# Moving the last batch's final layer norm onto one engine, and reordering the router and bias steps of the steady loop

A Trainium2 kernel in raw Bass, reviewed for correctness before it was run.

## The reference

~~~python
import numpy as np
import jax
import jax.numpy as jnp
def _softmax(x, axis=-1):
    return jax.nn.softmax(x, axis=axis)
def _gelu(x):
    return jax.nn.gelu(x, approximate=True)
def _silu(x):
    return jax.nn.silu(x)
def _sigmoid(x):
    return jax.nn.sigmoid(x)
def _layernorm(x, axis=-1, eps=1e-05):
    m = jnp.mean(x, axis=axis, keepdims=True)
    v = jnp.var(x, axis=axis, keepdims=True)
    return (x - m) / jnp.sqrt(v + eps)
def _scatter_add(tgt, idx, src, axis=0):
    return tgt.at[idx].add(src)
def _segment_sum(src, seg, n):
    return jax.ops.segment_sum(src, seg, n)
kernel_name = 'mk_seq_postln_d1_jaxref_r8_97cdf3'
def setup_inputs(seed: int=0):
    np.random.seed(seed)
    _w = jnp.asarray
    def _L0_attn_setup():
        import jax, jax.numpy as jnp
        import numpy as np
        D = 128
        B, L = (4, 1024)
        EPS = 1e-06
        key = jax.random.key(seed)
        ks = jax.random.split(key, 5)
        scale = 0.02
        X = jax.random.normal(ks[0], (B, L, D), dtype=jnp.float32)
        Wq = jax.random.normal(ks[1], (D, D), dtype=jnp.float32) * scale
        Wk = jax.random.normal(ks[2], (D, D), dtype=jnp.float32) * scale
        Wv = jax.random.normal(ks[3], (D, D), dtype=jnp.float32) * scale
        Wc = jax.random.normal(ks[4], (D, D), dtype=jnp.float32) * scale
        return {'X': X, 'Wq': Wq, 'Wk': Wk, 'Wv': Wv, 'Wc': Wc}
    _L0_attn_in = _L0_attn_setup()
    def _L0_ffn_setup():
        import jax, jax.numpy as jnp
        import numpy as np
        B, S, D, F, E, TOP_K = (4, 256, 128, 512, 8, 2)
        LN_EPS = 1e-05
        key = jax.random.key(seed)
        ks = jax.random.split(key, 4)
        sc = lambda fan_in: 1.0 / np.sqrt(fan_in)
        return {'x': jax.random.normal(ks[0], (B, S, D), jnp.float32), 'W1': jax.random.normal(ks[1], (E, D, F), jnp.float32) * sc(D), 'b1': jnp.zeros((E, F), jnp.float32), 'W2': jax.random.normal(ks[2], (E, F, D), jnp.float32) * sc(F), 'b2': jnp.zeros((E, D), jnp.float32), 'Wr': jax.random.normal(ks[3], (D, E), jnp.float32) * sc(D), 'br': jnp.zeros((E,), jnp.float32), 'gamma': jnp.ones((D,), jnp.float32), 'beta': jnp.zeros((D,), jnp.float32)}
    _L0_ffn_in = _L0_ffn_setup()
    _d = {'L0_attn_X': _L0_attn_in['X'], 'L0_attn_Wq': _L0_attn_in['Wq'], 'L0_attn_Wk': _L0_attn_in['Wk'], 'L0_attn_Wv': _L0_attn_in['Wv'], 'L0_attn_Wc': _L0_attn_in['Wc'], 'L0_ffn_W1': _L0_ffn_in['W1'], 'L0_ffn_b1': _L0_ffn_in['b1'], 'L0_ffn_W2': _L0_ffn_in['W2'], 'L0_ffn_b2': _L0_ffn_in['b2'], 'L0_ffn_Wr': _L0_ffn_in['Wr'], 'L0_ffn_br': _L0_ffn_in['br'], 'L0_ffn_gamma': _L0_ffn_in['gamma'], 'L0_ffn_beta': _L0_ffn_in['beta']}
    _x0 = _d['L0_attn_X']
    _d['L0_attn_X'] = jax.random.normal(jax.random.fold_in(jax.random.key(seed), 1), (8, 256, 128), dtype=_x0.dtype)
    del _x0
    return _d
def reference(L0_attn_X, L0_attn_Wq, L0_attn_Wk, L0_attn_Wv, L0_attn_Wc, L0_ffn_W1, L0_ffn_b1, L0_ffn_W2, L0_ffn_b2, L0_ffn_Wr, L0_ffn_br, L0_ffn_gamma, L0_ffn_beta):
    def _L0_attn_ref(X, Wq, Wk, Wv, Wc):
        import jax, jax.numpy as jnp
        import numpy as np
        D = 128
        B, L = (4, 1024)
        EPS = 1e-06
        V = jnp.einsum('bld,de->ble', X, Wv)
        K = jnp.exp(jnp.einsum('bld,de->ble', X, Wk))
        K_factor = jnp.cumsum(K, axis=1) + EPS
        S = jnp.cumsum(K * V, axis=1) / K_factor
        Q = jax.nn.sigmoid(jnp.einsum('bld,de->ble', X, Wq))
        O = S * Q
        return jnp.einsum('bld,de->ble', O, Wc)
    def _L0_ffn_ref(x, W1, b1, W2, b2, Wr, br, gamma, beta):
        import jax, jax.numpy as jnp
        import numpy as np
        B, S, D, F, E, TOP_K = (4, 256, 128, 512, 8, 2)
        LN_EPS = 1e-05
        b, s, d = x.shape
        e = Wr.shape[1]
        rw = jax.nn.softmax(x.mean(axis=1) @ Wr + br, axis=-1)
        x_flat = x.reshape(-1, d)
        rw_tok = jnp.repeat(rw, s, axis=0)
        tk_w, tk_i = jax.lax.top_k(rw_tok, TOP_K)
        tk_w = jax.nn.softmax(tk_w, axis=-1)
        h = jax.nn.gelu(jnp.einsum('nd,edf->enf', x_flat, W1) + b1[:, None, :], approximate=False)
        expert_out = jnp.einsum('enf,efd->end', h, W2) + b2[:, None, :]
        onehot = jax.nn.one_hot(tk_i, e, dtype=x.dtype)
        cw = jnp.einsum('nk,nke->ne', tk_w, onehot)
        out = jnp.einsum('ne,end->nd', cw, expert_out).reshape(b, s, d)
        y = out + x
        mu = y.mean(axis=-1, keepdims=True)
        var = y.var(axis=-1, keepdims=True)
        return (y - mu) / jnp.sqrt(var + LN_EPS) * gamma + beta
    x = L0_attn_X
    x = _layernorm(x + _L0_attn_ref(x, L0_attn_Wq, L0_attn_Wk, L0_attn_Wv, L0_attn_Wc), axis=-1)
    x = _layernorm(x + _L0_ffn_ref(x, L0_ffn_W1, L0_ffn_b1, L0_ffn_W2, L0_ffn_b2, L0_ffn_Wr, L0_ffn_br, L0_ffn_gamma, L0_ffn_beta), axis=-1)
    return x
_drawn_inputs = setup_inputs
def setup_inputs(seed=0):
    import zlib
    import numpy as np
    out = dict(_drawn_inputs(seed))
    spreads = {'L0_ffn_b1': (0.0, 0.341),
     'L0_ffn_b2': (0.0, 0.278),
     'L0_ffn_br': (0.0, 0.1),
     'L0_ffn_gamma': (1.0, 0.2),
     'L0_ffn_beta': (0.0, 0.1)}
    factors = {'L0_attn_Wq': 8.0, 'L0_attn_Wk': 8.0, 'L0_attn_Wv': 8.0, 'L0_attn_Wc': 8.0}
    for name, (base, spread) in spreads.items():
        noise = np.random.default_rng([zlib.crc32(name.encode()), seed]).standard_normal(out[name].shape)
        drawn = base * np.exp(spread * noise) if base else spread * noise
        out[name] = jnp.asarray(drawn.astype(out[name].dtype))
    for name, factor in factors.items():
        out[name] = (out[name] * factor).astype(out[name].dtype)
    return out
~~~

## The kernel before

This version passed the check below.

~~~python
import concourse.bass as bass
from concourse import mybir
from contextlib import ExitStack
F32 = mybir.dt.float32
U32 = mybir.dt.uint32
ALU = mybir.AluOpType
ACT = mybir.ActivationFunctionType
AX = mybir.AxisListType
ATTN_EPS = 1e-6
LN_EPS = 1e-5
TOP_K = 2
def attention_free_moe_block(nc, xt_d, x_d, wkvqc_d, w1b_d, w2_d, b2_d, wr_d, rows_d, ident_d, out_d):
    B, S, D = x_d.shape
    E = w1b_d.shape[0]
    NF = w2_d.shape[2] // D
    F = NF * D
    NT = S // 128
    GB = 512 // S
    G, GS = B // GB, GB * S
    WARM = 3
    WARM_AGAIN = 5
    R = 4
    assert D == 128 and S == 256 and B % 2 == 0 and B >= 4
    with ExitStack() as ctx:
        def sb(name, shape, dt=F32):
            return ctx.enter_context(nc.sbuf_tensor(name, shape, dt))
        def psum(name, shape, dt=F32):
            return ctx.enter_context(nc.psum_tensor(name, shape, dt))
        def sem(name):
            return ctx.enter_context(nc.semaphore(name))
        xt = sb("xt", [D, B * S])
        x_tok = sb("x_tok", [128, B * NT, D])
        wkvqc = sb("wkvqc", [D, 4 * D])
        wc_half = sb("wc_half", [D, D])
        wr = sb("wr", [D, E])
        rows = sb("rows", [128, E + 2 * D])
        ident = sb("ident", [128, 128])
        ones = sb("ones", [128, S])
        gelu_warm = sb("gelu_warm", [128, 1])
        neg_half = sb("neg_half", [128, NT])
        br_row = rows[:, 0:E]
        gamma_row = rows[:, E:E + D]
        beta_row = rows[:, E + D:E + 2 * D]
        k_exp = sb("k_exp", [D, B * S])
        v_sb = sb("v_sb", [D, B * S])
        q_tanh = sb("q_tanh", [D, B * S])
        k_sum = [sb(f"k_sum{p}", [D, S]) for p in range(R)]
        k_inv = [sb(f"k_inv{p}", [D, S]) for p in range(R)]
        kv = [sb(f"kv{p}", [D, S]) for p in range(R)]
        kv_sum = [sb(f"kv_sum{p}", [D, S]) for p in range(R)]
        kv_gate = [sb(f"kv_gate{p}", [D, S]) for p in range(R)]
        o_t = [sb(f"o_t{p}", [D, S]) for p in range(R)]
        res1 = [sb(f"res1_{p}", [128, NT, D]) for p in range(R)]
        x1 = [sb(f"x1_{p}", [128, NT, D]) for p in range(R)]
        x1_t = [sb(f"x1_t{p}", [D, S]) for p in range(R)]
        x1_sum = [sb(f"x1_sum{p}", [D, 1]) for p in range(R)]
        logits = [sb(f"logits{p}", [128, E]) for p in range(R)]
        top = [sb(f"top{p}", [128, E]) for p in range(R)]
        top_i = [sb(f"top_i{p}", [128, E], U32) for p in range(R)]
        top_d = [sb(f"top_d{p}", [128, E]) for p in range(R)]
        th8 = [sb(f"th8_{p}", [128, E]) for p in range(R)]
        den8 = [sb(f"den8_{p}", [128, E]) for p in range(R)]
        inv8 = [sb(f"inv8_{p}", [128, E]) for p in range(R)]
        exp8 = [sb(f"exp8_{p}", [128, E]) for p in range(R)]
        sum8 = [sb(f"sum8_{p}", [128, 1]) for p in range(R)]
        isum8 = [sb(f"isum8_{p}", [128, 1]) for p in range(R)]
        dp = [sb(f"dp{p}", [128, 1]) for p in range(R)]
        th2 = [sb(f"th2_{p}", [128, 1]) for p in range(R)]
        w_top = [sb(f"w_top{p}", [128, TOP_K]) for p in range(R)]
        w1b = [sb(f"w1b{s}", [D, F + NF]) for s in range(R * TOP_K)]
        w2 = [sb(f"w2_{s}", [128, NF, D]) for s in range(R * TOP_K)]
        b2 = [sb(f"b2_{s}", [128, D]) for s in range(R * TOP_K)]
        h_t = [sb(f"h_t{k}", [128, NF, S]) for k in range(TOP_K)]
        b2w = [sb(f"b2w{k}", [128, D]) for k in range(TOP_K)]
        b2c = sb("b2c", [128, D])
        x1_b2 = [sb(f"x1_b2_{p}", [128, NT, D]) for p in range(R)]
        x1_beta = [sb(f"x1_beta{p}", [128, NT, D]) for p in range(R)]
        y0 = sb("y0", [128, NT, D])
        y = [sb(f"y_{p}", [128, NT, D]) for p in range(2)]
        z = sb("z", [128, NT, D])
        zg = sb("zg", [128, NT, D])
        u = [sb(f"u_{p}", [128, NT, D]) for p in range(2)]
        fin = [sb(f"fin{p}", [128, NT, D]) for p in range(2)]
        stats = [[sb(f"stats{n}_{p}", [128, NT, 6]) for p in range(R)] for n in range(3)]
        mv = [[sb(f"mv{n}_{p}", [128, NT, 2]) for p in range(R)] for n in range(3)]
        var_eps = [[sb(f"var_eps{n}_{p}", [128, NT]) for p in range(R)] for n in range(3)]
        neg_mean = [[sb(f"neg_mean{n}_{p}", [128, NT]) for p in range(R)] for n in range(3)]
        rstd = [[sb(f"rstd{n}_{p}", [128, NT]) for p in range(R)] for n in range(3)]
        shift = [[sb(f"shift{n}_{p}", [128, NT]) for p in range(R)] for n in range(3)]
        bank = [psum(f"bank{n}", [128, 512]) for n in range(8)]
        kvq_ps = [bank[0:3], bank[5:8]]
        first_k_ps = [bank[3][:, 0:S], bank[0][:, 0:S]]
        warm_ps = bank[2][:, 0:S]
        attn_ps = bank[3][:, 0:S]
        x1t_ps = bank[4][:, 0:S]
        logit_ps = bank[4][:, S:S + E]
        h_ps = [bank[0:2], bank[5:7]]
        out_ps = [bank[2], bank[7]]
        in_k = sem("in_k")
        in_xt = [sem(f"in_xt{n}") for n in range(G)]
        in_x = sem("in_x")
        in_small = sem("in_small")
        const_ok = sem("const_ok")
        wc_ok = sem("wc_ok")
        k_in_ps = sem("k_in_ps")
        v_in_ps = sem("v_in_ps")
        q_in_ps = sem("q_in_ps")
        k_exp_ok = sem("k_exp_ok")
        v_ok = sem("v_ok")
        q_tanh_ok = sem("q_tanh_ok")
        k_sum_ok = sem("k_sum_ok")
        k_inv_ok = sem("k_inv_ok")
        kv_ok = sem("kv_ok")
        kv_sum_ok = sem("kv_sum_ok")
        kv_gate_ok = sem("kv_gate_ok")
        o_t_ok = sem("o_t_ok")
        attn_in_ps = sem("attn_in_ps")
        res1_ok = sem("res1_ok")
        stats_ok = [sem(f"stats_ok{n}") for n in range(3)]
        mv_ok = [sem(f"mv_ok{n}") for n in range(3)]
        neg_mean_ok = [sem(f"neg_mean_ok{n}") for n in range(3)]
        eps_ok = [sem(f"eps_ok{n}") for n in range(3)]
        rstd_ok = [sem(f"rstd_ok{n}") for n in range(3)]
        shift_ok = [sem(f"shift_ok{n}") for n in range(3)]
        x1_ok = sem("x1_ok")
        x1t_in_ps = sem("x1t_in_ps")
        x1_t_ok = sem("x1_t_ok")
        logit_in_ps = sem("logit_in_ps")
        logits_ok = sem("logits_ok")
        top_ok = sem("top_ok")
        top_i_ok = sem("top_i_ok")
        top_d_ok = sem("top_d_ok")
        th8_ok = sem("th8_ok")
        den8_ok = sem("den8_ok")
        inv8_ok = sem("inv8_ok")
        exp8_ok = sem("exp8_ok")
        sum8_ok = sem("sum8_ok")
        isum8_ok = sem("isum8_ok")
        dp_ok = sem("dp_ok")
        th2_ok = sem("th2_ok")
        w_top_ok = sem("w_top_ok")
        w1_in = [sem(f"w1_in{s}") for s in range(R * TOP_K)]
        w2_in = [sem(f"w2_in{s}") for s in range(R * TOP_K)]
        b2_in = [sem(f"b2_in{s}") for s in range(R * TOP_K)]
        h_in_ps = sem("h_in_ps")
        h_ok = sem("h_ok")
        out_in_ps = sem("out_in_ps")
        b2w_ok = sem("b2w_ok")
        b2c_ok = sem("b2c_ok")
        x1_b2_ok = sem("x1_b2_ok")
        x1_beta_ok = sem("x1_beta_ok")
        y0_ok = sem("y0_ok")
        y_ok = sem("y_ok")
        z_ok = sem("z_ok")
        zg_ok = sem("zg_ok")
        u_ok = sem("u_ok")
        center_ok = sem("center_ok")
        fin_last_ok = sem("fin_last_ok")
        fin_ok = sem("fin_ok")
        out_dma = [sem(f"out_dma{p}") for p in range(2)]
        block = ctx.enter_context(nc.Block())
        def k_count(b):
            return b + 1 if b < GB else b // GB + GB
        @block.sync
        def _(sp):
            for g in range(G):
                sp.dma_start(xt[:, g * GS:(g + 1) * GS], xt_d[:, g * GS:(g + 1) * GS]).then_inc(in_xt[g], 16)
                if g == 1:
                    sp.dma_start(wr[:, :], wr_d).then_inc(in_small, 16)
                    sp.dma_start(rows[:, :], rows_d.partition_broadcast(128)).then_inc(in_small, 16)
                    sp.dma_start(ident[:, :], ident_d).then_inc(in_small, 16)
                    sp.dma_start(x_tok[:, :, :], x_d.rearrange("b (j t) d -> t (b j) d", t=128)).then_inc(in_x, 16)
            def fetch(b):
                sp.wait_ge(top_i_ok, b + 1)
                if b >= R:
                    sp.wait_ge(out_in_ps, TOP_K * (b - R + 1))
                    sp.wait_ge(x1_b2_ok, b - R + 1)
                expert = []
                for k in range(TOP_K):
                    s = TOP_K * (b % R) + k
                    expert.append(sp.value_load(top_i[b % R][0:1, k:k + 1], min_val=0, max_val=E - 1))
                    sp.dma_start(w1b[s][:, :], w1b_d[bass.ds(expert[k], 1), :, :].rearrange("e p n -> (e p) n")
                                 ).then_inc(w1_in[s], 16)
                for k, e in enumerate(expert):
                    s = TOP_K * (b % R) + k
                    sp.dma_start(w2[s][:, :, :].rearrange("p c d -> p (c d)"),
                                 w2_d[bass.ds(e, 1), :, :].rearrange("e p n -> (e p) n")).then_inc(w2_in[s], 16)
                    sp.dma_start(b2[s][:, :], b2_d[bass.ds(e, 1), :].partition_broadcast(128)
                                 .rearrange("p e d -> p (e d)")).then_inc(b2_in[s], 16)
            def store(b):
                sp.wait_ge(fin_ok, b + 1)
                sp.dma_start(out_d[b, :, :].rearrange("(j t) d -> t j d", t=128),
                             fin[b % 2][:, :, :]).then_inc(out_dma[b % 2], 16)
            for b in range(B):
                fetch(b)
                if b >= 3:
                    store(b - 3)
            for b in range(B - 3, B):
                if b == B - 1:
                    sp.wait_ge(fin_last_ok, 1)
                store(b)
            for p in range(2):
                sp.wait_ge(out_dma[p], 16 * (B // 2))
        @block.tensor
        def _(pe):
            def project_first_k(b):
                pe.wait_ge(in_xt[0], 16)
                pe.matmul(first_k_ps[b], wkvqc[:, 0:D], xt[:, b * S:(b + 1) * S], start=True,
                          stop=True).then_inc(k_in_ps, 1)
            def project(g, n, ready):
                pe.wait_ge(in_xt[g], 16)
                pe.matmul(kvq_ps[g % 2][n][:, :], wkvqc[:, n * D:(n + 1) * D], xt[:, g * GS:(g + 1) * GS],
                          start=True, stop=True).then_inc(ready, 1)
            def project_k(g):
                if g >= 2:
                    pe.wait_ge(k_exp_ok, k_count(GB * (g - 2) + 1))
                project(g, 0, k_in_ps)
            def project_v(g):
                if g >= 2:
                    pe.wait_ge(v_ok, g - 1)
                project(g, 1, v_in_ps)
            def project_q(g):
                if g >= 2:
                    pe.wait_ge(q_tanh_ok, g - 1)
                project(g, 2, q_in_ps)
            def keep_warm(n):
                for _ in range(n):
                    pe.matmul(warm_ps, ones[:, 0:128], ones[:, :], start=True, stop=True)
            def attn_out(b):
                pe.wait_ge(o_t_ok, b + 1)
                if b == 0:
                    pe.wait_ge(wc_ok, 1)
                else:
                    pe.wait_ge(res1_ok, b)
                for t in range(NT):
                    mm = pe.matmul(attn_ps[:, t * D:(t + 1) * D], o_t[b % R][:, t * 128:(t + 1) * 128], wc_half[:, :],
                                   start=True, stop=True)
                mm.then_inc(attn_in_ps, 1)
            def transpose_x1(b):
                pe.wait_ge(x1_ok, b + 1)
                if b == 0:
                    pe.wait_ge(in_small, 48)
                else:
                    pe.wait_ge(logits_ok, b)
                for t in range(NT):
                    mm = pe.transpose(x1t_ps[:, t * 128:(t + 1) * 128], x1[b % R][:, t, :], ident[:, :])
                mm.then_inc(x1t_in_ps, 1)
            def router(b):
                pe.wait_ge(x1_t_ok, b + 1)
                pe.matmul(logit_ps, x1_sum[b % R][:, 0:1].to_broadcast([D, 128]), wr[:, :], start=True,
                          stop=True).then_inc(logit_in_ps, 1)
            def up(b, k):
                s = TOP_K * (b % R) + k
                pe.wait_ge(w1_in[s], 16 * (b // R + 1))
                if b == 0:
                    pe.wait_ge(v_ok, G - 1 + k)
                else:
                    pe.wait_ge(h_ok, TOP_K * (b - 1) + k + 1)
                for c in range(NF):
                    mm = pe.matmul(h_ps[k][c // 2][:, (c % 2) * S:(c % 2 + 1) * S], w1b[s][:, c * D:(c + 1) * D],
                                   x1_t[b % R][:, :], start=True, stop=True)
                    if c % 2:
                        mm.then_inc(h_in_ps, 1)
            def down(b, k):
                s = TOP_K * (b % R) + k
                pe.wait_ge(w2_in[s], 16 * (b // R + 1))
                pe.wait_ge(h_ok, TOP_K * b + k + 1)
                if k == 0 and b < 2:
                    pe.wait_ge(q_tanh_ok, G - 1 + b)
                if k == 0 and b >= 2:
                    pe.wait_ge(y_ok, b - 1)
                for t in range(NT):
                    for c in range(NF):
                        mm = pe.matmul(out_ps[b % 2][:, k * S + t * D:k * S + (t + 1) * D],
                                       h_t[k][:, c, t * 128:(t + 1) * 128], w2[s][:, c, :],
                                       start=(c == 0), stop=(c == NF - 1))
                mm.then_inc(out_in_ps, 1)
            pe.wait_ge(const_ok, 1)
            keep_warm(WARM)
            pe.wait_ge(in_k, 16)
            project_first_k(0)
            project_v(0)
            project_first_k(1)
            project_q(0)
            project_k(1)
            project_v(1)
            project_q(1)
            attn_out(0)
            project_k(2)
            project_v(2)
            project_q(2)
            project_k(3)
            project_v(3)
            transpose_x1(0)
            attn_out(1)
            router(0)
            project_q(3)
            pe.wait_ge(q_tanh_ok, G - 1)
            keep_warm(WARM_AGAIN)
            attn_out(2)
            transpose_x1(1)
            router(1)
            up(0, 0)
            for b in range(B):
                if 0 < b and b + 2 < B:
                    transpose_x1(b + 2)
                up(b, 1)
                if b == 0:
                    transpose_x1(b + 2)
                if b + 3 < B:
                    attn_out(b + 3)
                down(b, 0)
                if b + 2 < B:
                    router(b + 2)
                if b + 1 < B:
                    up(b + 1, 0)
                down(b, 1)
        @block.scalar
        def _(act):
            act.dma_start(wkvqc[:, :], wkvqc_d).then_inc(in_k, 16)
            def columns(g):
                return slice(g * GS, (g + 1) * GS)
            def exp_first_k(b):
                act.wait_ge(k_in_ps, k_count(b))
                nc.scalar.activation(k_exp[:, b * S:(b + 1) * S], first_k_ps[b], ACT.Exp).then_inc(k_exp_ok, 1)
            def exp_k(g):
                act.wait_ge(k_in_ps, k_count(GB * g))
                nc.scalar.activation(k_exp[:, columns(g)], kvq_ps[g % 2][0][:, :], ACT.Exp).then_inc(k_exp_ok, 1)
            def copy_v(g):
                act.wait_ge(v_in_ps, g + 1)
                nc.scalar.copy(v_sb[:, columns(g)], kvq_ps[g % 2][1][:, :]).then_inc(v_ok, 1)
            def tanh_q(g):
                act.wait_ge(q_in_ps, g + 1)
                nc.scalar.activation(q_tanh[:, columns(g)], kvq_ps[g % 2][2][:, :], ACT.Tanh,
                                     scale=0.5).then_inc(q_tanh_ok, 1)
            def norm(n, src, dst, b, done, tiles=NT):
                act.wait_ge(shift_ok[n], b + 1)
                for t in range(tiles):
                    a = nc.scalar.activation(dst[:, t, :], src[:, t, :], ACT.Identity, bias=shift[n][b % R][:, t:t + 1],
                                             scale=rstd[n][b % R][:, t:t + 1])
                a.then_inc(done, 1)
            def norm1(b):
                if b >= R:
                    act.wait_ge(x1_beta_ok, b - R + 1)
                norm(0, res1[b % R], x1[b % R], b, x1_ok)
            def evacuate_x1t(b):
                act.wait_ge(x1t_in_ps, b + 1)
                nc.scalar.activation(x1_t[b % R][:, :], x1t_ps, ACT.Identity,
                                     accum_out=x1_sum[b % R][:, :]).then_inc(x1_t_ok, 1)
            def gelu(b, k):
                q = TOP_K * b + k
                if b >= 1:
                    act.wait_ge(out_in_ps, q - 1)
                for c in range(NF):
                    if c % 2 == 0:
                        act.wait_ge(h_in_ps, NF // 2 * q + c // 2 + 1)
                    a = nc.scalar.activation(h_t[k][:, c, :], h_ps[k][c // 2][:, (c % 2) * S:(c % 2 + 1) * S],
                                             ACT.Gelu, bias=w1b[TOP_K * (b % R) + k][:, F + c:F + c + 1])
                a.then_inc(h_ok, 1)
            def router_tanh8(b):
                act.wait_ge(top_d_ok, b + 1)
                nc.scalar.activation(th8[b % R][:, :], top_d[b % R][:, :], ACT.Tanh, scale=0.5).then_inc(th8_ok, 1)
            def router_tanh2(b):
                act.wait_ge(dp_ok, b + 1)
                nc.scalar.activation(th2[b % R][:, :], dp[b % R][:, :], ACT.Tanh, scale=0.5).then_inc(th2_ok, 1)
            def norm2(b):
                norm(1, y[b % 2], z, b, z_ok)
            def norm3(b):
                if b >= 2:
                    act.wait_ge(out_dma[b % 2], 16 * (b // 2))
                norm(2, u[b % 2], fin[b % 2], b, fin_ok, NT if b < B - 1 else 1)
            exp_first_k(0)
            copy_v(0)
            exp_first_k(1)
            tanh_q(0)
            for g in range(1, 3):
                exp_k(g)
                copy_v(g)
                tanh_q(g)
            norm1(0)
            exp_k(3)
            copy_v(3)
            evacuate_x1t(0)
            tanh_q(3)
            act.wait_ge(const_ok, 2)
            nc.scalar.activation(gelu_warm[:, :], ones[:, 0:1], ACT.Gelu)
            norm1(1)
            evacuate_x1t(1)
            router_tanh8(0)
            norm1(2)
            gelu(0, 0)
            router_tanh8(1)
            for b in range(B + 1):
                if 0 < b and b + 2 < B:
                    evacuate_x1t(b + 2)
                if b < B:
                    gelu(b, 1)
                if b > 1:
                    norm3(b - 2)
                if b == 0:
                    evacuate_x1t(b + 2)
                if b < B:
                    router_tanh2(b)
                if 0 < b < B:
                    norm2(b - 1)
                if b + 3 < B:
                    norm1(b + 3)
                if b + 1 < B:
                    gelu(b + 1, 0)
                if b + 2 < B:
                    router_tanh8(b + 2)
            norm3(B - 1)
        @block.vector
        def _(dve):
            def cols(a, b):
                return a[:, b * S:(b + 1) * S]
            def sum_keys(b):
                dve.wait_ge(k_exp_ok, k_count(b))
                nc.vector.tensor_tensor_scan(k_sum[b % R][:, :], ones[:, :], cols(k_exp, b), ATTN_EPS, ALU.mult,
                                             ALU.add).then_inc(k_sum_ok, 1)
            def invert_keys(b):
                dve.wait_ge(k_sum_ok, b + 1)
                nc.vector.reciprocal(k_inv[b % R][:, :], k_sum[b % R][:, :]).then_inc(k_inv_ok, 1)
            def sum_kv(b):
                dve.wait_ge(kv_ok, b + 1)
                nc.vector.tensor_tensor_scan(kv_sum[b % R][:, :], ones[:, :], kv[b % R][:, :], 0.0, ALU.mult,
                                             ALU.add).then_inc(kv_sum_ok, 1)
            def gate_kv(b):
                dve.wait_ge(q_tanh_ok, b // GB + 1)
                dve.wait_ge(kv_sum_ok, b + 1)
                nc.vector.scalar_tensor_tensor(out=kv_gate[b % R][:, :], in0=cols(q_tanh, b), scalar=1.0,
                                               in1=kv_sum[b % R][:, :], op0=ALU.add,
                                               op1=ALU.mult).then_inc(kv_gate_ok, 1)
            def attend(b):
                dve.wait_ge(kv_gate_ok, b + 1)
                dve.wait_ge(k_inv_ok, b + 1)
                nc.vector.tensor_tensor(o_t[b % R][:, :], kv_gate[b % R][:, :], k_inv[b % R][:, :],
                                        ALU.mult).then_inc(o_t_ok, 1)
            def add_x(b):
                dve.wait_ge(attn_in_ps, b + 1)
                nc.vector.tensor_tensor(res1[b % R][:, :, :], attn_ps.rearrange("p (j d) -> p j d", d=D),
                                        x_tok[:, b * NT:(b + 1) * NT, :], ALU.add).then_inc(res1_ok, 1)
            def tile_stats(n, src, b, ready):
                dve.wait_ge(ready, b + 1)
                for t in range(NT):
                    nc.vector.bn_stats(stats[n][b % R][:, t, :], src[:, t, :]).then_inc(stats_ok[n], 1)
                for t in range(NT):
                    dve.wait_ge(stats_ok[n], NT * b + t + 1)
                    nc.vector.bn_aggr(mv[n][b % R][:, t, :], stats[n][b % R][:, t, :]).then_inc(mv_ok[n], 1)
            def prepare_norm(n, b):
                dve.wait_ge(mv_ok[n], NT * (b + 1))
                nc.vector.tensor_scalar(var_eps[n][b % R][:, :], mv[n][b % R][:, :, 1], LN_EPS, None, ALU.add).then_inc(eps_ok[n], 1)
                nc.vector.tensor_scalar(neg_mean[n][b % R][:, :], mv[n][b % R][:, :, 0], -1.0, None,
                                        ALU.mult).then_inc(neg_mean_ok[n], 1)
            def add_br(b):
                dve.wait_ge(logit_in_ps, b + 1)
                nc.vector.scalar_tensor_tensor(out=logits[b % R][:, :], in0=logit_ps, scalar=1.0 / S, in1=br_row,
                                               op0=ALU.mult, op1=ALU.add).then_inc(logits_ok, 1)
            def sort_logits(b):
                dve.wait_ge(logits_ok, b + 1)
                nc.vector.max(top[b % R][:, :], logits[b % R][:, :]).then_inc(top_ok, 1)
            def find_experts(b):
                dve.wait_ge(top_ok, b + 1)
                nc.vector.max_index(top_i[b % R][:, :], top[b % R][:, :], logits[b % R][:, :]).then_inc(top_i_ok, 1)
            def below_top(b):
                nc.vector.tensor_scalar(top_d[b % R][:, :], top[b % R][:, :], top[b % R][:, 0:1], None,
                                        ALU.subtract).then_inc(top_d_ok, 1)
            def exp_denominator(b):
                dve.wait_ge(th8_ok, b + 1)
                nc.vector.tensor_scalar(den8[b % R][:, :], th8[b % R][:, :], -1.0, 1.0, ALU.mult,
                                        ALU.add).then_inc(den8_ok, 1)
            def exp_inverse(b):
                dve.wait_ge(den8_ok, b + 1)
                nc.vector.reciprocal(inv8[b % R][:, :], den8[b % R][:, :]).then_inc(inv8_ok, 1)
            def exp_value(b):
                dve.wait_ge(inv8_ok, b + 1)
                nc.vector.tensor_scalar(exp8[b % R][:, :], inv8[b % R][:, :], 2.0, -1.0, ALU.mult,
                                        ALU.add).then_inc(exp8_ok, 1)
            def exp_sum(b):
                dve.wait_ge(exp8_ok, b + 1)
                nc.vector.tensor_reduce(sum8[b % R][:, :], exp8[b % R][:, :], AX.X, ALU.add).then_inc(sum8_ok, 1)
            def exp_sum_inverse(b):
                dve.wait_ge(sum8_ok, b + 1)
                nc.vector.reciprocal(isum8[b % R][:, :], sum8[b % R][:, :]).then_inc(isum8_ok, 1)
            def top_two_apart(b):
                dve.wait_ge(isum8_ok, b + 1)
                nc.vector.scalar_tensor_tensor(out=dp[b % R][:, :], in0=exp8[b % R][:, 0:1],
                                               scalar=exp8[b % R][:, 1:2], in1=isum8[b % R][:, :],
                                               op0=ALU.subtract, op1=ALU.mult).then_inc(dp_ok, 1)
            def top_weights(b):
                dve.wait_ge(th2_ok, b + 1)
                nc.vector.tensor_scalar(w_top[b % R][:, 0:1], th2[b % R][:, :], 0.5, 0.5, ALU.mult, ALU.add)
                nc.vector.tensor_scalar(w_top[b % R][:, 1:2], th2[b % R][:, :], -0.5, 0.5, ALU.mult,
                                        ALU.add).then_inc(w_top_ok, 1)
            def combine_first(b):
                dve.wait_ge(x1_b2_ok, b + 1)
                dve.wait_ge(out_in_ps, TOP_K * (b + 1))
                nc.vector.scalar_tensor_tensor(out=y0[:, :, :], in0=expert_out(b, 0), scalar=w_top[b % R][:, 0:1],
                                               in1=x1_b2[b % R][:, :, :], op0=ALU.mult,
                                               op1=ALU.add).then_inc(y0_ok, 1)
            def combine_second(b):
                dve.wait_ge(y0_ok, b + 1)
                nc.vector.scalar_tensor_tensor(out=y[b % 2][:, :, :], in0=expert_out(b, 1),
                                               scalar=w_top[b % R][:, 1:2], in1=y0[:, :, :], op0=ALU.mult,
                                               op1=ALU.add).then_inc(y_ok, 1)
            def expert_out(b, k):
                return out_ps[b % 2][:, k * S:(k + 1) * S].rearrange("p (j d) -> p j d", d=D)
            def add_x1(b):
                dve.wait_ge(zg_ok, b + 1)
                nc.vector.tensor_tensor(u[b % 2][:, :, :], zg[:, :, :], x1_beta[b % R][:, :, :],
                                        ALU.add).then_inc(u_ok, 1)
            def center_last(b):
                dve.wait_ge(neg_mean_ok[1], b + 1)
                for t in range(NT):
                    c = nc.vector.scalar_tensor_tensor(out=z[:, t, :], in0=y[b % 2][:, t, :],
                                                       scalar=neg_mean[1][b % R][:, t:t + 1], in1=gamma_row,
                                                       op0=ALU.add, op1=ALU.mult)
                c.then_inc(center_ok, 1)
            def scale_last(b):
                dve.wait_ge(center_ok, 1)
                dve.wait_ge(rstd_ok[1], b + 1)
                for t in range(NT):
                    c = nc.vector.scalar_tensor_tensor(out=u[b % 2][:, t, :], in0=z[:, t, :],
                                                       scalar=rstd[1][b % R][:, t:t + 1],
                                                       in1=x1_beta[b % R][:, t, :], op0=ALU.mult, op1=ALU.add)
                c.then_inc(u_ok, 1)
            def finish_last(b):
                dve.wait_ge(shift_ok[2], b + 1)
                dve.wait_ge(out_dma[b % 2], 16 * (b // 2))
                for t in range(1, NT):
                    c = nc.vector.tensor_scalar(fin[b % 2][:, t, :], u[b % 2][:, t, :], rstd[2][b % R][:, t:t + 1],
                                                shift[2][b % R][:, t:t + 1], ALU.mult, ALU.add)
                c.then_inc(fin_last_ok, 1)
            nc.vector.memset(ones[:, :], 1.0).then_inc(const_ok, 1)
            nc.vector.memset(neg_half[:, :], -0.5).then_inc(const_ok, 1)
            dve.wait_ge(in_k, 16)
            nc.vector.tensor_scalar(wc_half[:, :], wkvqc[:, 3 * D:4 * D], 0.5, None, ALU.mult).then_inc(wc_ok, 1)
            dve.wait_ge(const_ok, 2)
            sum_keys(0)
            invert_keys(0)
            sum_keys(1)
            sum_kv(0)
            gate_kv(0)
            attend(0)
            sum_kv(1)
            sum_keys(2)
            dve.wait_ge(in_x, 16)
            add_x(0)
            tile_stats(0, res1[0], 0, res1_ok)
            gate_kv(1)
            prepare_norm(0, 0)
            invert_keys(1)
            attend(1)
            sum_keys(3)
            sum_kv(2)
            add_x(1)
            tile_stats(0, res1[1], 1, res1_ok)
            gate_kv(2)
            prepare_norm(0, 1)
            dve.wait_ge(in_small, 48)
            add_br(0)
            sort_logits(0)
            find_experts(0)
            invert_keys(2)
            below_top(0)
            attend(2)
            sum_kv(3)
            add_x(2)
            tile_stats(0, res1[2], 2, res1_ok)
            gate_kv(3)
            prepare_norm(0, 2)
            exp_denominator(0)
            add_br(1)
            exp_inverse(0)
            sort_logits(1)
            exp_value(0)
            find_experts(1)
            below_top(1)
            exp_sum(0)
            invert_keys(3)
            attend(3)
            for b in range(B + 1):
                last, now, soon, attn, far = b - 1, b, b + 2, b + 3, b + 4
                if b > 0:
                    combine_first(last)
                if now < B:
                    exp_sum_inverse(now)
                if b > 0:
                    combine_second(last)
                if now < B:
                    top_two_apart(now)
                if b > 0:
                    tile_stats(1, y[last % 2], last, y_ok)
                if far < B:
                    sum_keys(far)
                if b > 0:
                    prepare_norm(1, last)
                if far < B:
                    invert_keys(far)
                if attn < B:
                    add_x(attn)
                if attn < B:
                    tile_stats(0, res1[attn % R], attn, res1_ok)
                if now < B:
                    top_weights(now)
                if attn < B:
                    prepare_norm(0, attn)
                if soon < B:
                    add_br(soon)
                if far < B:
                    sum_kv(far)
                if soon < B:
                    sort_logits(soon)
                if b + 1 < B:
                    exp_denominator(b + 1)
                if soon < B:
                    find_experts(soon)
                    below_top(soon)
                if 0 < b < B:
                    add_x1(last)
                if b == B:
                    center_last(last)
                    scale_last(last)
                if b + 1 < B:
                    exp_inverse(b + 1)
                if far < B:
                    gate_kv(far)
                if b > 0:
                    tile_stats(2, u[last % 2], last, u_ok)
                if b + 1 < B:
                    exp_value(b + 1)
                if far < B:
                    attend(far)
                if b > 0:
                    prepare_norm(2, last)
                if b + 1 < B:
                    exp_sum(b + 1)
            finish_last(B - 1)
        @block.gpsimd
        def _(pool):
            def k_times_v(b):
                pool.wait_ge(k_exp_ok, k_count(b))
                pool.wait_ge(v_ok, b // GB + 1)
                if b >= R:
                    pool.wait_ge(kv_sum_ok, b - R + 1)
                nc.gpsimd.tensor_tensor(kv[b % R][:, :], k_exp[:, b * S:(b + 1) * S], v_sb[:, b * S:(b + 1) * S],
                                        ALU.mult).then_inc(kv_ok, 1)
            def rsqrt(n, b):
                pool.wait_ge(eps_ok[n], b + 1)
                nc.gpsimd.tensor_tensor(rstd[n][b % R][:, :], var_eps[n][b % R][:, :], neg_half[:, :], ALU.pow).then_inc(rstd_ok[n], 1)
                pool.wait_ge(neg_mean_ok[n], b + 1)
                pool.wait_ge(rstd_ok[n], b + 1)
                nc.gpsimd.tensor_tensor(shift[n][b % R][:, :], neg_mean[n][b % R][:, :], rstd[n][b % R][:, :],
                                        ALU.mult).then_inc(shift_ok[n], 1)
            def weigh_b2(b):
                pool.wait_ge(w_top_ok, b + 1)
                for k in range(TOP_K):
                    s = TOP_K * (b % R) + k
                    pool.wait_ge(b2_in[s], 16 * (b // R + 1))
                    m = nc.gpsimd.tensor_scalar(b2w[k][:, :], b2[s][:, :], w_top[b % R][:, k:k + 1], 1.0, ALU.mult,
                                                ALU.mult)
                m.then_inc(b2w_ok, 1)
                pool.wait_ge(b2w_ok, b + 1)
                nc.gpsimd.tensor_tensor(b2c[:, :], b2w[0][:, :], b2w[1][:, :], ALU.add).then_inc(b2c_ok, 1)
            def add_b2(b):
                pool.wait_ge(b2c_ok, b + 1)
                pool.wait_ge(x1_ok, b + 1)
                nc.gpsimd.tensor_tensor(x1_b2[b % R][:, :, :], x1[b % R][:, :, :],
                                        b2c[:, :].unsqueeze(1).to_broadcast([128, NT, D]), ALU.add
                                        ).then_inc(x1_b2_ok, 1)
            def add_beta(b):
                pool.wait_ge(x1_ok, b + 1)
                nc.gpsimd.tensor_tensor(x1_beta[b % R][:, :, :], x1[b % R][:, :, :],
                                        beta_row.unsqueeze(1).to_broadcast([128, NT, D]), ALU.add
                                        ).then_inc(x1_beta_ok, 1)
            def scale_gamma(b):
                pool.wait_ge(z_ok, b + 1)
                nc.gpsimd.tensor_tensor(zg[:, :, :], z[:, :, :], gamma_row.unsqueeze(1).to_broadcast([128, NT, D]),
                                        ALU.mult).then_inc(zg_ok, 1)
            k_times_v(0)
            k_times_v(1)
            pool.wait_ge(const_ok, 2)
            rsqrt(0, 0)
            k_times_v(2)
            rsqrt(0, 1)
            k_times_v(3)
            pool.wait_ge(in_small, 48)
            rsqrt(0, 2)
            for b in range(B + 1):
                if b + 4 < B:
                    k_times_v(b + 4)
                if b > 0:
                    rsqrt(1, b - 1)
                if b < B:
                    add_beta(b)
                if 0 < b < B:
                    scale_gamma(b - 1)
                if b + 3 < B:
                    rsqrt(0, b + 3)
                if b < B:
                    weigh_b2(b)
                    add_b2(b)
                if b > 0:
                    rsqrt(2, b - 1)
def kernel(**inputs):
    import numpy as _np
    import concourse.bacc as _bacc
    from concourse.bass_utils import run_bass_kernel_spmd as _run
    X = _np.asarray(inputs["L0_attn_X"])
    W1, W2 = _np.asarray(inputs["L0_ffn_W1"]), _np.asarray(inputs["L0_ffn_W2"])
    B, S, D = X.shape
    E, _, F = W1.shape
    NF = F // D
    row = lambda *names: [_np.asarray(inputs[n]).reshape(1, -1) for n in names]
    arrays = {
        "xt": X.transpose(2, 0, 1).reshape(D, B * S),
        "x": X,
        "wkvqc": _np.concatenate([_np.asarray(inputs["L0_attn_W" + n]) for n in "kvqc"], axis=1),
        "w1b": _np.concatenate([W1, _np.asarray(inputs["L0_ffn_b1"]).reshape(E, NF, D).transpose(0, 2, 1)], axis=2),
        "w2": W2.reshape(E, NF, D, D).transpose(0, 2, 1, 3).reshape(E, D, NF * D),
        "b2": _np.asarray(inputs["L0_ffn_b2"]),
        "wr": _np.asarray(inputs["L0_ffn_Wr"]),
        "rows": _np.concatenate(row("L0_ffn_br", "L0_ffn_gamma", "L0_ffn_beta"), axis=1),
        "ident": _np.eye(128, dtype=_np.float32),
    }
    arrays = {n: _np.ascontiguousarray(a) for n, a in arrays.items()}
    nc = _bacc.Bacc("TRN2", target_bir_lowering=False, num_devices=1)
    aps = [nc.dram_tensor("in_" + n, a.shape, F32, kind="ExternalInput").ap() for n, a in arrays.items()]
    out = nc.dram_tensor("out", X.shape, F32, kind="ExternalOutput").ap()
    attention_free_moe_block(nc, *aps, out)
    r = _run(nc, [{"in_" + n: a for n, a in arrays.items()}], core_ids=[0])
    return r.results[0]["out"]
~~~

## The change

The last batch's third layer norm was split between ScalarE and VectorE. It now runs wholly on VectorE as `(u + neg_mean) * rstd`, so the kernel's tail no longer waits for Pool's `shift` product or for a second completion semaphore. In the steady loop the top-two weight chain (`top_two_apart`, `router_tanh2`, `top_weights`, `weigh_b2`, `add_b2`) moves earlier on all three engines, so that `x1_b2` is ready sooner for `combine_first`. `add_beta`, whose result is needed later, moves towards the end of Pool's trip.

~~~diff
--- before.py
+++ after.py
@@ -195,10 +195,8 @@
                 fetch(b)
                 if b >= 3:
                     store(b - 3)
             for b in range(B - 3, B):
-                if b == B - 1:
-                    sp.wait_ge(fin_last_ok, 1)
                 store(b)
             for p in range(2):
                 sp.wait_ge(out_dma[p], 16 * (B // 2))
         @block.tensor
@@ -332,11 +330,11 @@
             def tanh_q(g):
                 act.wait_ge(q_in_ps, g + 1)
                 nc.scalar.activation(q_tanh[:, columns(g)], kvq_ps[g % 2][2][:, :], ACT.Tanh,
                                      scale=0.5).then_inc(q_tanh_ok, 1)
-            def norm(n, src, dst, b, done, tiles=NT):
+            def norm(n, src, dst, b, done):
                 act.wait_ge(shift_ok[n], b + 1)
-                for t in range(tiles):
+                for t in range(NT):
                     a = nc.scalar.activation(dst[:, t, :], src[:, t, :], ACT.Identity, bias=shift[n][b % R][:, t:t + 1],
                                              scale=rstd[n][b % R][:, t:t + 1])
                 a.then_inc(done, 1)
             def norm1(b):
@@ -367,9 +365,9 @@
                 norm(1, y[b % 2], z, b, z_ok)
             def norm3(b):
                 if b >= 2:
                     act.wait_ge(out_dma[b % 2], 16 * (b // 2))
-                norm(2, u[b % 2], fin[b % 2], b, fin_ok, NT if b < B - 1 else 1)
+                norm(2, u[b % 2], fin[b % 2], b, fin_ok)
             exp_first_k(0)
             copy_v(0)
             exp_first_k(1)
             tanh_q(0)
@@ -393,24 +391,22 @@
             for b in range(B + 1):
                 if 0 < b and b + 2 < B:
                     evacuate_x1t(b + 2)
                 if b < B:
+                    router_tanh2(b)
                     gelu(b, 1)
                 if b > 1:
                     norm3(b - 2)
                 if b == 0:
                     evacuate_x1t(b + 2)
-                if b < B:
-                    router_tanh2(b)
                 if 0 < b < B:
                     norm2(b - 1)
                 if b + 3 < B:
                     norm1(b + 3)
                 if b + 1 < B:
                     gelu(b + 1, 0)
                 if b + 2 < B:
                     router_tanh8(b + 2)
-            norm3(B - 1)
         @block.vector
         def _(dve):
             def cols(a, b):
                 return a[:, b * S:(b + 1) * S]
@@ -524,14 +520,16 @@
                                                        scalar=rstd[1][b % R][:, t:t + 1],
                                                        in1=x1_beta[b % R][:, t, :], op0=ALU.mult, op1=ALU.add)
                 c.then_inc(u_ok, 1)
             def finish_last(b):
-                dve.wait_ge(shift_ok[2], b + 1)
+                dve.wait_ge(neg_mean_ok[2], b + 1)
+                dve.wait_ge(rstd_ok[2], b + 1)
                 dve.wait_ge(out_dma[b % 2], 16 * (b // 2))
-                for t in range(1, NT):
-                    c = nc.vector.tensor_scalar(fin[b % 2][:, t, :], u[b % 2][:, t, :], rstd[2][b % R][:, t:t + 1],
-                                                shift[2][b % R][:, t:t + 1], ALU.mult, ALU.add)
-                c.then_inc(fin_last_ok, 1)
+                for t in range(NT):
+                    c = nc.vector.tensor_scalar(fin[b % 2][:, t, :], u[b % 2][:, t, :],
+                                                neg_mean[2][b % R][:, t:t + 1], rstd[2][b % R][:, t:t + 1],
+                                                ALU.add, ALU.mult)
+                c.then_inc(fin_ok, 1)
             nc.vector.memset(ones[:, :], 1.0).then_inc(const_ok, 1)
             nc.vector.memset(neg_half[:, :], -0.5).then_inc(const_ok, 1)
             dve.wait_ge(in_k, 16)
             nc.vector.tensor_scalar(wc_half[:, :], wkvqc[:, 3 * D:4 * D], 0.5, None, ALU.mult).then_inc(wc_ok, 1)
@@ -580,30 +578,28 @@
             invert_keys(3)
             attend(3)
             for b in range(B + 1):
                 last, now, soon, attn, far = b - 1, b, b + 2, b + 3, b + 4
+                if now < B:
+                    exp_sum_inverse(now)
+                    top_two_apart(now)
                 if b > 0:
                     combine_first(last)
-                if now < B:
-                    exp_sum_inverse(now)
-                if b > 0:
                     combine_second(last)
-                if now < B:
-                    top_two_apart(now)
                 if b > 0:
                     tile_stats(1, y[last % 2], last, y_ok)
+                if now < B:
+                    top_weights(now)
+                if b > 0:
+                    prepare_norm(1, last)
                 if far < B:
                     sum_keys(far)
-                if b > 0:
-                    prepare_norm(1, last)
                 if far < B:
                     invert_keys(far)
                 if attn < B:
                     add_x(attn)
                 if attn < B:
                     tile_stats(0, res1[attn % R], attn, res1_ok)
-                if now < B:
-                    top_weights(now)
                 if attn < B:
                     prepare_norm(0, attn)
                 if soon < B:
                     add_br(soon)
@@ -691,16 +687,16 @@
                     k_times_v(b + 4)
                 if b > 0:
                     rsqrt(1, b - 1)
                 if b < B:
-                    add_beta(b)
+                    weigh_b2(b)
+                    add_b2(b)
                 if 0 < b < B:
                     scale_gamma(b - 1)
                 if b + 3 < B:
                     rsqrt(0, b + 3)
                 if b < B:
-                    weigh_b2(b)
-                    add_b2(b)
+                    add_beta(b)
                 if b > 0:
                     rsqrt(2, b - 1)
 def kernel(**inputs):
     import numpy as _np
~~~

## The check

The check is the build for the chip, then a run in the instruction-level simulator with its race detector on. The run must end, and the outputs must be finite and agree with the reference within bounds. The ways it can end:

A. it passes
B. a data race: two accesses to the same memory (SBUF, PSUM or DRAM) that nothing orders, a PSUM bank conflict among them
C. a semaphore race: a wait that different increments can meet, or an increment or clear that is not ordered with a wait and can change what the wait sees
D. deadlock or hang: instructions wait on each other for ever, whether the build finds the cycle, the simulator stops, or the run times out
E. NaN or inf turns up in an output or on the way
F. wrong values: finite, but they differ from the reference by more than the check allows
G. a read of memory that was never written or still holds another tile's data, or an access out of bounds
H. the build refuses the kernel: no space, an operand or instruction that the hardware rules do not allow, or a check of the builder such as low-precision accumulation
I. the chip stops the program with an error

## The review, before the run

Sizes: B=8, NT=2, R=4, GB=2, G=4.

**Reordered loop, deadlock.** In trip b VectorE starts with `exp_sum_inverse(now)` and `top_two_apart(now)`. They need only `exp_sum(b)` from the previous trip or the preamble. ScalarE's `router_tanh2(b)` follows on `dp_ok`, before `gelu(b, 1)`. `top_weights(b)` then waits for `th2_ok`, and `prepare_norm(1, last)` comes after it.

Pool's `rsqrt(1, b-1)` needs that `prepare_norm`, then `weigh_b2(b)` needs `w_top_ok`, which is already given. `scale_gamma(b-1)` needs `norm2(b-1)`, later in the same ScalarE trip, which does not wait on anything behind it in Pool. PE's `router(b+2)` needs `down(b, 0)`, hence `gelu(b, 0)` from the trip before. No cycle found.

**Reuse after the Pool reorder.**
- `x1[b % R]`: `norm1(b)` waits `x1_beta_ok >= b-R+1`, which covers `add_beta(b-4)`. The `add_b2(b-4)` read is covered because `combine_first(b-4)` waits `x1_b2_ok` before VectorE reaches `prepare_norm(0, b)`, which feeds `shift_ok[0]`. Safe.
- `b2c`, `b2w`: `w_top_ok >= b+1` comes after `combine_first(b-1)`, which waited for `add_b2(b-1)`. Safe.
- `x1_beta`: `add_x1(b)` still relies on Pool order, `add_beta(b)` before `scale_gamma(b)` one trip later, as before. `scale_last(7)` relies on `rsqrt(1, 7)` following `add_beta(7)`, also as before.
- `z`, `zg`: the chain through `zg_ok`, `add_x1` and `prepare_norm(1)` is unchanged.
- `dp`, `th2`, `w_top`: four slots each, with `th2_ok` and `x1_b2_ok` between uses. Safe.
- PSUM banks 2, 3, 4 and 7: the waits on `y_ok`, `res1_ok`, `logits_ok` and `x1_t_ok` are untouched.

**Numerics.** `(u + neg_mean) * rstd` is the same norm. Both pointer scalars are fp32. `finish_last` waits for `neg_mean_ok[2]`, `rstd_ok[2]` and `out_dma[1] >= 48`. The last clears the old `fin[1]` content stored by `store(5)`. All of `fin[1]` is written, t = 0 and 1.

**`fin_ok`, the place of least trust.** ScalarE now raises it seven times, in `norm3(0)` to `norm3(6)`, with `norm3(6)` in trip b=8. VectorE raises it once, by `c.then_inc(fin_ok, 1)` in `finish_last(7)`. The total is 8, so `store(7)` waiting for 8 is sound and nothing hangs.

`store(6)` waits `sp.wait_ge(fin_ok, b + 1)`, that is 7. Seven can be the seven ScalarE increments, or six of them plus VectorE's. Only an ordering of `norm3(6)`, or of SP's wait for 7, before `finish_last(7)` would rule out the second case:
- `neg_mean_ok[2] >= 8` is VectorE's own.
- `rstd_ok[2] >= 8` comes from Pool's `rsqrt(2, 7)`, fed by VectorE's `center_last`/`scale_last`. The last batch skips `norm2` on ScalarE. Pool's latest link to ScalarE is `z_ok >= 7` from `norm2(6)`, which precedes `norm3(6)` in ScalarE's program.
- `out_dma[1] >= 48` proves `store(5)`, which precedes SP's wait for 7. It says nothing of `norm3(6)`.
- `u` and `fin` alternate by parity, so batch 7 touches neither `u[0]` nor `fin[0]`.

Nothing but `store(6)` consumes `norm3(6)`. VectorE's increment is therefore unordered both with ScalarE's seventh and with SP's wait for 7. If it came first, the DMA would read `fin[0]` while ScalarE still writes it.

In the likely timing `norm3(6)` finishes well before VectorE's long tail, so the values would come out right. The race detector does not go by that luck. The earlier version avoided this case with a separate `fin_last_ok`; that semaphore is still allocated but no longer used.

The earlier wait for 6 in `store(5)` is safe, because `finish_last` cannot run until `store(5)` has landed. The exposure is exactly one wait. A data race on `fin[0]` is the same fault seen from the memory side, but the semaphore ambiguity is the more direct report.

Chances: A 10%, B 9%, C 76%, D 2%, E 0.5%, F 1%, G 0.5%, H 0.5%, I 0.5%.

Forecast: C

## The result

The version failed with a semaphore race.

~~~text
SemaphoreRace: DVE (I-1733) increments semaphore 196:fin_ok from 7 to 8 and is not ordered after SP (I-473)'s wait for it >= 7, which can be met by Activation (I-1130) (incremented it to 7) and also by this update: on hardware the wait may pass after either.
~~~

## The repair

A later version passed the same check. Against the failing version:

~~~diff
--- before.py
+++ after.py
@@ -188,7 +188,10 @@
                     sp.dma_start(b2[s][:, :], b2_d[bass.ds(e, 1), :].partition_broadcast(128)
                                  .rearrange("p e d -> p (e d)")).then_inc(b2_in[s], 16)
             def store(b):
-                sp.wait_ge(fin_ok, b + 1)
+                if b < B - 1:
+                    sp.wait_ge(fin_ok, b + 1)
+                else:
+                    sp.wait_ge(fin_last_ok, 1)
                 sp.dma_start(out_d[b, :, :].rearrange("(j t) d -> t j d", t=128),
                              fin[b % 2][:, :, :]).then_inc(out_dma[b % 2], 16)
             for b in range(B):
@@ -528,7 +531,7 @@
                     c = nc.vector.tensor_scalar(fin[b % 2][:, t, :], u[b % 2][:, t, :],
                                                 neg_mean[2][b % R][:, t:t + 1], rstd[2][b % R][:, t:t + 1],
                                                 ALU.add, ALU.mult)
-                c.then_inc(fin_ok, 1)
+                c.then_inc(fin_last_ok, 1)
             nc.vector.memset(ones[:, :], 1.0).then_inc(const_ok, 1)
             nc.vector.memset(neg_half[:, :], -0.5).then_inc(const_ok, 1)
             dve.wait_ge(in_k, 16)
~~~

## Which parts matter

Each of these was run through the same check:

- only the part of the repair at lines 191 to 191 (from `sp.wait_ge(fin_ok, b + 1)`) of the failing version: failed with a semaphore race, as before
- only the part of the repair at lines 531 to 531 (from `c.then_inc(fin_ok, 1)`) of the failing version: deadlocked ("DeadlockException: Deadlock detected! / simulate(): machine quiescent with 5 timeline(s) still parked — deadlock: /   core 0 I-2002: parked on SemWait { wait: SyncWait { sync_type: semaphore, id: 97, ant_name: Some("barrier_Pool_Activation_PE_DVE_SP_release"), wait_mode: sem_ge_imm, wait_value: Some(1), wait_reg: None }, receive_overhead_ns: 4 }")

## Why

**The fault.** The change removed `norm3(B - 1)` from ScalarE and let `finish_last` on VectorE end with `c.then_inc(fin_ok, 1)`. The semaphore `fin_ok` now has two raisers. With B = 8, ScalarE raises it seven times, in `norm3(0)` to `norm3(6)`. VectorE raises it once, in `finish_last(7)`.

SP waits with `sp.wait_ge(fin_ok, b + 1)`. The only wait for 7 is in `store(6)`, so that is the SP wait the message names. The only VectorE increment of `fin_ok` is in `finish_last(7)`, so that is the named DVE update. The Activation update that reached 7 is the seventh from ScalarE, in `norm3(6)`.

A count of 7 can be made in two ways: seven ScalarE increments, or six of them and VectorE's one. In the simulated run ScalarE came first, since the message has the DVE step going from 7 to 8. The checker objects because nothing forces that order.

What `finish_last(7)` waits for shows this:
- `neg_mean_ok[2]` is raised by VectorE itself.
- `rstd_ok[2]` is raised by Pool's `rsqrt(2, 7)`, whose input comes from VectorE's statistics of `u[1]`.
- `out_dma[b % 2]` at 48 proves that `store(1)`, `store(3)` and `store(5)` landed. SP's wait for 7 comes after `store(5)`.

With `norm3(B - 1)` gone, `norm3(6)` is also the last work ScalarE does in its program. Its only increment is to `fin_ok`, which only SP waits for. Between its waits for 7 and for 8, SP raises only `out_dma[0]`, which VectorE does not wait for, so nothing orders `finish_last(7)` after `norm3(6)`. The smaller counts are safe: `store(5)` waits for 6, and `finish_last(7)` cannot run until that store has landed. The wait for 8 in `store(7)` needs both raisers and is sound.

**The repair.** Line 531 becomes `c.then_inc(fin_last_ok, 1)`, and `store(7)` waits `sp.wait_ge(fin_last_ok, 1)`. ScalarE alone now raises `fin_ok`, to 7, and the waits on it run from 1 to 7. VectorE alone raises `fin_last_ok`, to 1. The wait in `store(6)` can only be met after `norm3(6)` has written `fin[0]`. This is a cure, since it adds the order that was missing.

Line 531 removes the race, and line 191 is its necessary partner. The runs of parts agree:
- With line 191 alone, VectorE still raises `fin_ok`, and the race is reported as before.
- With line 531 alone, the run deadlocks. In code order, `store(7)` is SP's last store and waits for `fin_ok` at 8. The last raiser is `norm3(6)` at 7, and `finish_last(7)` raises `fin_last_ok`, which nobody waits for. No holder remains that could supply the eighth increment.

The printed deadlock text names one of five parked timelines, at a barrier release. That the SP wait is the root follows from the count, not from the text.

The moved router chain, the moved `add_beta` and the form `(u + neg_mean) * rstd` are untouched by the repair, and the repaired version passes with them.

**Not settled.** No run shows VectorE's increment arriving first. No run shows whether the checker would also have reported a data race on `fin[0]`.

## On a chip

It could do harm: if VectorE's increment came before that of `norm3(6)`, the DMA of `store(6)` could read `fin[0]` before ScalarE had finished it, and output rows of batch 6 could hold batch 4's old values with no error raised. This rests on the code and on the architecture overview of the Trainium skill, which says that engines run in parallel and are ordered only by semaphores. In the simulated run ScalarE came first, and how often a chip would take the other order is not run.

## The review in hindsight

The review was right, in the letter and in the exact wait. The deciding step was to count the raisers of `fin_ok` by engine and then ask of the wait for 7, "Seven can be the seven ScalarE increments, or six of them plus VectorE's." It did not stop at the total of 8, which agrees with the last wait and looks correct.

It then went through each thing that `finish_last(7)` waits for and closed it. It also separated the safe wait for 6 from the exposed wait for 7 by way of `out_dma`, and the tool's message names just that wait.

Its list of links from VectorE back to ScalarE leaves out the route through `combine_first(7)`, `out_in_ps` and `h_ok`. That route reaches only `gelu(7, 1)`, which precedes `norm3(6)`, so the result stands. A shorter proof was at hand: after the removal of `norm3(B - 1)`, `norm3(6)` is ScalarE's last work and raises nothing but `fin_ok`, which only SP waits for.

## What to carry to other kernels

When the last trip of some work moves to another engine, look at the semaphore that the old engine raised: if the new engine raises it too, a right total does not make the earlier waits right. For each wait, list every increment that could bring the count there, and require that each one not meant to meet it is ordered after the wait or after all the increments that are meant to meet it. A separate semaphore for the second raiser removed the ambiguity here, but its increment and its wait must move together: here one half alone kept the race and the other half deadlocked. The DMA page of the Trainium skill gives the same rule for transfers in flight that share one semaphore.
